# A change to a kernel

A Trainium2 kernel in Tile. Each change is traced through the code before it is run; then its result is given, and at the end why.

## The inputs

The reference program's inputs, by name, type and shape:

~~~text
x: float32 [12500, 64]
src: int32 [212500]
dst: int32 [212500]
edge_attr_8: float32 [212500, 8]
edge_type_16: int32 [212500]
L0_gnn_weight: float32 [16, 64, 64]
L1_gnn_W1: float32 [136, 64]
L1_gnn_b1: float32 [64]
L1_gnn_W2: float32 [64, 64]
L1_gnn_b2: float32 [64]
~~~

## The kernel

This version passes the check below. Parts that the changes do not touch are left out, as marked.

~~~python
from contextlib import ExitStack, contextmanager
import numpy as np
import concourse.bacc as bacc
import concourse.bass as bass
import concourse.tile as tile
from concourse import mybir
from concourse._compat import with_exitstack
from concourse.bass_utils import run_bass_kernel_spmd
from concourse.masks import make_identity, make_upper_triangular
F32 = mybir.dt.float32
BF16 = mybir.dt.bfloat16
I32 = mybir.dt.int32
# ... lines 13 to 18 left out
P = 128
N = 12500
D = 64
R = 16
# ... lines 23 to 43 left out
BS = 2
AHEAD2 = BS * P
# ... lines 46 to 62 left out
PMAX = max(b - a for a, b in zip(UPTO, UPTO[1:]))
# ... lines 64 to 80 left out
L2_Z, L2_HID, L2_PE, L2_ADD = (3, 1), (4, 1), (6, 1), (9, 1)
BEGIN = 8
def turns(lag, n, early=lambda g: 0, before=0):
    most, least = lag
    of = {}
    for g in range(n):
        of.setdefault(max(early(g), g - before + max(least, min(most, most - (g - (n - 40)) // 4))), []).append(g)
    return of
NW = NB * P + W
SLACK = 2
SN = BS * P
NFIN = NB // BS + 1
BLOCKS = [(BS * k, BS) for k in range(NFIN - 2)] + [(NB - 2, 1), (NB - 1, 1)]
NREG = NFIN - 3
FIN = [8 * (k + 1) + SLACK - 1 for k in range(NREG)] + [384, 388, NGC - 1]
STEP = [sum(f < g for f in FIN) for g in range(NGC)]
FIN1 = [8 * (k + 1) + SLACK - 1 + SHIFT for k in range(NREG)] + [384 + SHIFT, 388 + SHIFT, NG1 - 1]
STEP1 = [sum(f < g for f in FIN1) for g in range(NG1)]
def bounds():
    least, most = [(0, 0)], [(0, 0)]
    for k in range(NFIN - 1):
        b0, nb = BLOCKS[k]
        end = (b0 + nb) * P
        x = (FIN1[k] + 1 - SHIFT) * G * P
        least.append((x + end, end))
        ahead = end + AHEAD - WT
        if x + ahead < E:
            most.append((x + ahead, ahead))
        assert FIN[k] + SHIFT == FIN1[k] and AHEAD - WT <= AHEAD2 - W
    most.append((RAWE, RAWE - NOT * P))
    most.append((RAWE - 1, SN + AHEAD - WT))
    for c in range(1, PARTS):
        most.append((c * P * ROW, c * P * ROW - UPTO[c] * P))
    least.append((P * LROW, FIRST_LOOPS * P))
    for q in range(1, KPARTS):
        least.append((q * P * KROW, LOOPS_UPTO[q]))
    return least, most
LEAST, MOST = bounds()
WE = W + EA
EARLY = 4
NBW = 6
RG = 8
# ... lines 123 to 128 stand in the diff
NSB = NS // SB
CH = 17
assert NSB % CH == 0
JT = -(-NS // P)
REC = 4 + EA
EL = EA + 1
def bc(ap, axis, n, shape):
    return ap.unsqueeze(axis).to_broadcast(shape)
@with_exitstack
def gnn_kernel(
    ctx: ExitStack, tc, x, src, dst, etype, attr, attr_k, rows_c, rows_d, rows_l, raw_c, raw_f, step_2, step_c, least, most, w_rel, w1, b1, w2, b2, out
):
    nc = tc.nc
    V, S, G_, T = nc.vector, nc.scalar, nc.gpsimd, nc.tensor
    keep = ctx.enter_context(tc.tile_pool(name="keep", bufs=1))
    dram = ctx.enter_context(tc.tile_pool(name="dram", bufs=1, space=DRAM))
    h_rows = dram.tile([NB * P, D], F32, name="h_rows")
    a_rows = dram.tile([NB * P, D], F32, name="a_rows")
    a_early = dram.tile([NB * P, D], F32, name="a_early")
    b_rows = dram.tile([NW, D], F32, name="b_rows")
    x_mid = dram.tile([NB * P, D], F32, name="x_mid")
    attr_c = dram.tile([EC * EA, 1], F32, name="attr_c")
    attr_l = dram.tile([NB * P * EL, 1], F32, name="attr_l")
    turned_c = dram.tile([NGC * G * EA, P], F32, name="turned_c")
    turned_l = dram.tile([NB * EL, P], F32, name="turned_l")
    src_e = dram.tile([EARLY * 2, 2 * P], I32, name="src_e")
    dst_l = dram.tile([NGC, G * P], BF16, name="dst_l")
    edges_c = dram.tile([EC * 2, 1], I32, name="edges_c")
    t_loop = dram.tile([NB * P, 1], F32, name="t_loop")
    ident = keep.tile([P, P], F32, name="ident")
    make_identity(nc, ident)
    iota_n = keep.tile([P, P], F32, name="iota_n")
    G_.iota(iota_n, pattern=[[1, P]], base=0, channel_multiplier=0, allow_small_or_imprecise_dtypes=True)
    eps = keep.tile([P, 1], F32, name="eps")
    V.memset(eps, EPS)
    tail = N - (NB - 1) * P
    flag = keep.tile([1, 1], I32, name="flag")
    NCK = 2 * PARTS + 2 * (2 + (PARTS - 2) // 2) + 4 + 10 * KPARTS + 3
    odds = keep.tile([P, NCK], F32, name="odds")
    V.memset(odds, 0.0)
    odds_of = iter([odds[:, k : k + 1] for k in range(NCK)])
    iota_s = keep.tile([P, RW], F32, name="iota_s")
# ... lines 171 to 173 left out
    def stats(pool, x_b, nb, name):
# ... lines 175 to 177 left out
        for k in range(nb):
            V.bn_stats(st[:, k, :], x_b[:, k, :])
# ... lines 180 to 189 left out
        V.scalar_tensor_tensor(h, h, 0.0, bc(rs, 2, D, shape), op0=ALU.max, op1=ALU.mult)
# ... lines 191 to 196 left out
        for k, nb in enumerate(FRONT):
# ... lines 198 to 204 left out
    def front(pool, xf):
        for k, nb in enumerate(FRONT):
            j0 = sum(FRONT[:k])
            x_b = xf[:, j0 : j0 + nb, :]
            mv, rs = stats(pool, x_b, nb, "r")
# ... lines 210 to 212 left out
            for k in range(on_s):
                S.activation(x_b[:, k, :], x_b[:, k, :], AF.Relu, bias=off[:, k : k + 1], scale=rs[:, k : k + 1])
            if on_s < nb:
                v = slice(on_s, nb)
                shape = [P, nb - on_s, D]
                V.tensor_tensor(x_b[:, v, :], x_b[:, v, :], bc(mv[:, v, 0], 2, D, shape), op=ALU.subtract)
                V.scalar_tensor_tensor(x_b[:, v, :], x_b[:, v, :], 0.0, bc(rs[:, v], 2, D, shape), op0=ALU.max, op1=ALU.mult)
            nc.sync.dma_start(h_rows.rearrange("(p j) c -> p j c", p=P)[:, j0 : j0 + nb, :], x_b)
            yield last
    def in_order():
        with ExitStack() as c2:
            own = c2.enter_context(tc.tile_pool(name="own", bufs=1))
            land = c2.enter_context(tc.tile_pool(name="land", bufs=14))
# ... lines 226 to 243 left out
            V_, S_, T_, Q_, P_ = (InOrder(e) for e in (V, S, T, nc.sync, G_))
# ... lines 245 to 251 left out
            def first_of(rows, Q):
                d = prep.tile([P // 2, 2], I32, name="r_first")
                Q.dma_start(d, rows[:, 0, :1].rearrange("(h p) o -> p (h o)", h=2))
# ... lines 255 to 299 left out
            hid_l = [own.tile([P, BS, DA], F32, name=f"hid_l{k}") for k in range(2)]
# ... lines 301 to 330 left out
                for b in (NB - 2, NB - 1):
                    Q_.dma_start(a_early[b * P : (b + 1) * P, :], zero)
                yield
            def rest(n):
                for _ in range(n):
                    yield
            def weights_of_attributes():
                for t in b_win:
                    Q_.dma_start(t[W:, :], w1[2 * D :])
                    yield
            def sources_of_last(of, pool):
                for g in of:
                    s_bc = pool.tile([P, G * P], I32, name="s_bc", bufs=1)
                    Q_.dma_start(s_bc, src_e[2 * g : 2 * g + 2, :].rearrange("r e -> (r e)").unsqueeze(0).to_broadcast([P, G * P]))
                    yield from rest(8)
                    for k in range(2):
                        V_.tensor_scalar(of_last[g][k], s_bc, last_n[:, k : k + 1], None, op0=ALU.is_equal)
                        yield
            of_last = []
            def places_of(c, psA):
                b0, nt = UPTO[c], UPTO[c + 1] - UPTO[c]
                n = nt // 2
                words = edges_c[2 * P * b0 : 2 * P * (b0 + nt), :]
                q = prep.tile([PMAX // 2, 2, P, 2], I32, name="t_in")
                f = prep.tile([PMAX // 2, 1], I32, name="p_f", bufs=1)
                d = prep.tile([PMAX // 2, 2, P], F32, name="p_d", bufs=1)
                o = prep.tile([PMAX // 2, 2, P], BF16, name="p_o", bufs=1)
                Q_.dma_start(q[:n], words.rearrange("(r i e w) o -> r i e (w o)", i=2, e=P, w=2))
                to = words.rearrange("(g y) o -> g (y o)", y=2 * G * P)[:, 1:2]
                Q_.dma_start(f[:n], to.unsqueeze(1).to_broadcast([n // 2, 2, 1]))
                Q_.dma_start(first_row[:, b0 // G : (b0 + nt) // G], to.rearrange("g o -> o g"))
                yield from rest(12)
                V_.tensor_tensor(d[:n], q[:n, :, :, 1], f[:n].unsqueeze(2).to_broadcast([n, 2, P]), op=ALU.subtract)
                yield
                V_.tensor_single_scalar(next(odds_of)[:n], d[:n, 1, P - 1 :], float(W), op=ALU.is_ge)
                V_.tensor_copy(o[:n], d[:n])
                Q_.dma_start(dst_l[b0 // G : (b0 + nt) // G, :].rearrange("g (h e) -> (g h) e", h=2), o[:n].rearrange("r i e -> r (i e)"))
                if c == 0:
                    e = prep.tile([EARLY * 2, 2, P], I32, name="p_e", bufs=1)
                    V_.tensor_single_scalar(e, q[: EARLY * 2, :, :, 0], SRC - 1, op=ALU.bitwise_and)
                    Q_.dma_start(src_e[:, :], e.rearrange("r i e -> r (i e)"))
                yield from take(bank)
# ... lines 373 to 379 stand in the diff
            def load_halves(to, t, q, w, n, at=0):
                for h in range(2):
                    of = bass.AP(
                        tensor=t.tensor,
                        offset=t.offset + ((q * P + h) * KROW + at) * w,
                        ap=[[2 * KROW * w, P // 2], [1, n * w]],
                    )
                    Q_.dma_start(to[h * P // 2 : (h + 1) * P // 2], of)
            def first_halves(q):
                f = prep.tile([P // 2, 2], I32, name="r_first")
                Q_.dma_start(f, bass.AP(tensor=dst.tensor, offset=dst.offset + q * P * KROW, ap=[[2 * KROW, P // 2], [KROW, 2]]))
                return f
            def wide(mask, shape):
                return mask.unsqueeze(len(shape) - 1).to_broadcast(shape)
            KA = max(KWIN * EA, KLOOP // 2 * EL, 7 * (LWIN + 1))
            def big():
                return prep.tile([P, KA], I32, name="k_a", bufs=1)
            def shifted(a, v, n, w, piece, keep, psA, slow=0):
                e = 0
                while e < w - n:
                    m = min(432, w - n - e)
                    move = psA.tile([P, 512], I32, name="move", bufs=1)[:, :m]
                    V_.tensor_single_scalar(move, v[:, e + n : e + n + m], n, op=ALU.bitwise_and)
                    for i in range(0, m, piece):
                        k = min(piece, m - i)
                        V_.copy_predicated(
                            a[:, e + i : e + i + k],
                            wide(move[:, i : i + k], [P, k, a.shape[2]]),
                            a[:, e + n + i : e + n + i + k],
                        )
                        yield from rest(1 + slow)
                    if keep:
                        V_.copy_predicated(v[:, e : e + m], move, v[:, e + n : e + n + m])
                    e += m
            def kept(q, psA):
                firsts = first_halves(q)
                d = prep.tile([P, KWIN + 1], I32, name="k_d", bufs=1)
                a = big()[:, : KWIN * EA]
                load_halves(d, dst, q, 1, KWIN + 1)
                load_halves(a.bitcast(F32), attr, q, EA, KWIN)
                d0 = prep.tile([P, 1], F32, name="k_d0")
                few = prep.tile([P, 1], F32, name="k_few")
# ... lines 422 to 434 left out
                V_.tensor_single_scalar(next(odds_of), past[:, KWIN - 1 : KWIN], float(KWIN - 1 - KCL), op=ALU.is_gt)
                V_.tensor_single_scalar(few, past[:, KROW : KROW + 1], float(KROW - KCL), op=ALU.is_lt)
                V_.scalar_tensor_tensor(next(odds_of), d[:, KROW : KROW + 1], float(N), few, op0=ALU.is_lt, op1=ALU.mult)
# ... lines 438 to 446 left out
                closed.append(q)
            closed, found, turned_upto = [], [], [0]
            def loop_attrs(q, psA):
# ... lines 450 to 463 left out
                for h in range(2):
# ... lines 465 to 483 left out
                    V_.scalar_tensor_tensor(
                        gaps, few, float(IN_SUB), few, op0=ALU.is_gt, op1=ALU.mult, accum_out=next(odds_of)
                    )
                    yield
                    V_.scalar_tensor_tensor(
                        t[:, :own_e], ends[:, :own_e], -1.0, ends[:, :own_e], op0=ALU.add, op1=ALU.mult, accum_out=next(odds_of)
# ... lines 490 to 492 left out
                    V_.scalar_tensor_tensor(
                        t[:, :own_e], t[:, :own_e], 1.0, ends[:, :own_e], op0=ALU.mult, op1=ALU.mult, accum_out=next(odds_of)
                    )
                    yield
                    if h:
                        V_.tensor_single_scalar(next(odds_of), past[:, KROW - w : KROW - w + 1], float(KLN), op=ALU.is_gt)
                        V_.tensor_single_scalar(low, past[:, w:], float(KLN), op=ALU.is_lt)
                        V_.scalar_tensor_tensor(next(odds_of), d[:, w:], float(N), low, op0=ALU.is_lt, op1=ALU.mult)
# ... lines 501 to 509 left out
                    )
                    yield
                    V_.tensor_tensor(v2f, bc(few, 2, IN_SUB, shape2), bc(iota_s[:, :IN_SUB], 1, m, shape2), op=ALU.is_gt)
                    V_.tensor_tensor(
                        v2[:, h * m * IN_SUB : (h + 1) * m * IN_SUB].rearrange("p (b j) -> p b j", j=IN_SUB),
                        v2f, bc(gaps, 2, IN_SUB, shape2), op=ALU.mult,
                    )
                    yield
                    a4 = a.rearrange("p (b e) c -> p b e c", e=SUB)
                    v3 = v.rearrange("p (b e) -> p b e", e=SUB)
                    for b0 in range(0, m, m // 2):
                        nb = m // 2
                        for k in range(4):
                            n = 1 << k
                            vb = v3[:, b0 : b0 + nb]
                            m3 = psA.tile([P, 512], I32, name="move", bufs=1)[:, : nb * SUB].rearrange("p (b e) -> p b e", e=SUB)
                            V_.tensor_single_scalar(m3, vb, n, op=ALU.bitwise_and)
                            for i0, i1 in ((0, nb // 2), (nb // 2, nb)):
                                V_.copy_predicated(
                                    a4[:, b0 + i0 : b0 + i1, : SUB - n],
                                    wide(m3[:, i0:i1, n:], [P, i1 - i0, SUB - n, EL]),
                                    a4[:, b0 + i0 : b0 + i1, n:],
                                )
                                yield from rest(1 + q)
                            if k < 3:
                                V_.copy_predicated(vb[:, :, : SUB - n], m3[:, :, n:], vb[:, :, n:])
                    S_.copy(
                        top[:, h * m * IN_SUB : (h + 1) * m * IN_SUB].rearrange("p (b j) c -> p b j c", j=IN_SUB),
                        a4[:, :, :IN_SUB].bitcast(F32),
                    )
                    yield
                for k in range(8):
                    yield from shifted(top.bitcast(I32), v2, 1 << k, nsub * IN_SUB, 114, k < 7, psA)
                yield from rest(POOL_AHEAD)
                yield from store(attr_l, to, top[:, :KLN].rearrange("p s c -> p (s c)"), rest, 8)
                found.append(q)
            def turn(of, t0, n, c, into, psA):
                t = prep.tile([P, P], F32, name="u_in", bufs=3)[:, : n * c]
                words = of[t0 * P * c : (t0 + n) * P * c, :]
                Q_.dma_start(
                    t.rearrange("p (t c) -> p t c", c=c), words.rearrange("(t p c) o -> p t (c o)", p=P, c=c)
                )
                yield
# ... lines 553 to 559 stand in the diff
                Q_.dma_start(into[t0 * c : (t0 + n) * c, :], o)
                yield
            def turn_all(of, b0, b1, c, into, psA):
                most = P // c
                parts = [turn(of, t, min(most, b1 - t), c, into, psA) for t in range(b0, b1, most)]
                for a in parts[:2]:
                    next(a)
                for a, ahead in zip(parts, parts[2:] + [iter(())] * 2):
                    next(ahead, None)
                    yield from rest(2)
                    yield from a
            def turns_of_attrs(psA):
                for q in range(KPARTS):
                    while len(found) <= q:
                        yield
                    yield from turn_all(attr_l, LOOPS_UPTO[q] // P, LOOPS_UPTO[q + 1] // P, EL, turned_l, psA)
                    turned_upto[0] = LOOPS_UPTO[q + 1] // P
                for q in range(KPARTS):
                    while len(closed) <= q:
                        yield
                    yield from turn_all(attr_c, UPTO[4 * q], UPTO[4 * q + 4], EA, turned_c, psA)
            def attrs(psA):
                for q in range(KPARTS):
                    yield from loop_attrs(q, psA)
                for q in range(KPARTS):
                    yield from kept(q, psA)
            def compact(c, rows, V, rest):
                row, win, cl = (ROW, WIN, CL) if c < 2 else (ROW2, WIN2, CL2)
                d0 = prep.tile([P, 1], F32, name="c_d0")
                few = prep.tile([P, 1], F32, name="c_few")
                rows, firsts = rows
                at = prep.tile([P // 2, 2], F32, name="c_at")
                to = prep.tile([P // 2, 2], I32, name="c_to")
                f = prep.tile([P, 3, WIN2 + 1], F32, name="c_f", bufs=1)[:, :, : win + 1]
                v = prep.tile([P, WIN2], I32, name="c_v", bufs=1)[:, :win]
                move = prep.tile([P, WIN2], I32, name="c_move", bufs=1)[:, :win]
                w = prep.tile([P, CL2, 2], I32, name="c_out", bufs=1)[:, :cl]
                dst_w, src_w, typ_w = rows[:, 0, :], rows[:, 1, :win], rows[:, 2, :win]
                past, m, word = f[:, 0, :], f[:, 1, :win], f[:, 2, :win]
                V.tensor_copy(d0, dst_w[:, :1])
                V.tensor_scalar(past, dst_w, d0, None, op0=ALU.subtract)
                yield
                V.tensor_tensor(m, past[:, 1:], past[:, :win], op=ALU.is_equal)
# ... lines 603 to 610 left out
                V.tensor_single_scalar(next(odds_of), past[:, win - 1 : win], float(win - 1 - cl), op=ALU.is_gt)
                V.tensor_single_scalar(few, past[:, row : row + 1], float(row - cl), op=ALU.is_lt)
                V.scalar_tensor_tensor(
                    next(odds_of), dst_w[:, row : row + 1], float(N), few, op0=ALU.is_lt, op1=ALU.mult
# ... lines 615 to 630 left out
            def store(table, to, rows, rest, pause=16):
                for half in range(2):
                    P_.indirect_dma_start(
                        out=table[:, :],
                        out_offset=bass.IndirectOffsetOnAxis(ap=to[:, half : half + 1], axis=0),
                        in_=rows[half * P // 2 : (half + 1) * P // 2],
                        in_offset=None,
                    )
                    yield from rest(pause)
            raw_code = own.tile([P, RAWT], F32, name="raw_code")
            raw_places = own.tile([1, RAWT], I32, name="raw_places")
            def codes_raw():
# ... lines 643 to 661 left out
                V_.scalar_tensor_tensor(bad, d, float(WT), d, op0=ALU.is_ge, op1=ALU.mult, accum_out=next(odds_of))
# ... lines 663 to 692 left out
            def loops(q, rows, pauses=(8, 16)):
                d0 = prep.tile([P, 1], F32, name="l_d0")
                few = prep.tile([P, 1], F32, name="l_few")
                rows, firsts, f = rows
# ... lines 697 to 699 left out
                dst_w, src_w, typ_w = rows[:, 0, :], rows[:, 1, :LWIN], rows[:, 2, :LWIN]
# ... lines 701 to 714 left out
                own_w = slice(0, LROW)
                V_.scalar_tensor_tensor(
                    typ[:, own_w], ends[:, own_w], -1.0, ends[:, own_w], op0=ALU.add, op1=ALU.mult, accum_out=next(odds_of)
# ... lines 718 to 721 left out
                V_.scalar_tensor_tensor(
                    typ[:, own_w], typ[:, own_w], 1.0, ends[:, own_w], op0=ALU.mult, op1=ALU.mult, accum_out=next(odds_of)
                )
                V_.tensor_single_scalar(next(odds_of), past[:, LROW : LROW + 1], float(LN), op=ALU.is_gt)
                V_.tensor_single_scalar(few, past[:, LWIN:], float(LN), op=ALU.is_lt)
                V_.scalar_tensor_tensor(next(odds_of), dst_w[:, LWIN:], float(N), few, op0=ALU.is_lt, op1=ALU.mult)
# ... lines 728 to 740 left out
                stored.append(q)
# ... lines 742 to 753 left out
            def codes(c, q, row, psA, V, S, T, rest):
# ... lines 755 to 776 left out
                V.tensor_single_scalar(next(odds_of)[:n], most[:n], float(WT), op=ALU.is_ge)
# ... lines 778 to 795 left out
                turned = psA.tile([P, 2, 2, PMAX // 2], F32, name="hT", bufs=1)
                for k, t in enumerate((sf, d)):
                    for i in range(2):
                        T.transpose(turned[:, k, i, :n], t[:, i, :], ident[:n, :n])
                    yield
                yield from rest(2)
                V.tensor_copy(src_c[:, b0 : b0 + nt].rearrange("p (r i) -> p i r", i=2), turned[:, 0, :, :n])
                S.copy(code[:, :nt].rearrange("p (r i) -> p i r", i=2), turned[:, 1, :, :n])
                bank.clear()
                yield
            bank = []
            def take(bank):
                while bank:
                    yield
                bank.append(1)
            def gather(table, idx, g, last, first=0):
                t = land.tile([P, G, D], F32, name="rows")
                tiles = [i for i in range(G) if first <= g * G + i < last]
                for i in tiles:
                    k = g * G + i
                    P_.indirect_dma_start(
                        out=t[:, i, :],
                        out_offset=None,
                        in_=table,
                        in_offset=bass.IndirectOffsetOnAxis(ap=idx[:, k : k + 1], axis=0),
                    )
                return t, tiles[-1] + 1
            def relations(code, k, n):
                off = wk.tile([P, G, RW], BF16, name="off_r")
                oh = wk.tile([P, G, RW], F32, name="oh_r", bufs=L1_PE[0] + 2)
                for i in range(n):
                    S_.activation(off[:, i, :], iota_s, AF.Abs, bias=code[:, k + i : k + i + 1])
                S_.activation(oh[:, :n, :], off[:, :n, :], AF.Relu, bias=1.0, scale=-1.0)
                return oh
            def windows(row, k, top, engine, n=RG):
                with behind(engine.engine):
                    _, vals = nc.values_load_multi_w_load_instructions(
                        row[0:1, k : k + n],
                        engines=(engine.engine.engine,),
                        min_val=0,
                        max_val=top,
                        skip_runtime_bounds_check_because="no less than 0, and no more than the last place",
                    )
                return vals
# ... lines 840 to 846 stand in the diff
                x_b = wk.tile([P, BS, D], F32, name="x_b", bufs=2)[:, :nb]
                rows = slice(b0 * P, (b0 + nb) * P)
                if b0 == NB - 1:
                    V_.memset(x_b, 0.0)
                    Q_.dma_start(x_b[:tail, 0], x[b0 * P :])
                else:
                    Q_.dma_start(x_b, x[rows].rearrange("(b p) d -> p b d", p=P))
                if long:
# ... lines 855 to 861 stand in the diff
                            by_d[k * D : (k + 1) * D, :],
                            lhsT=wrel[:, r + k, :],
                            rhs=t[:, r + k, : nb * P],
                            start=(r == 0),
                            stop=(r + 2 == RH),
# ... lines 867 to 879 stand in the diff
                mv = wk.tile([P, nb, 2], F32, name="s_mv")
                rs = wk.tile([P, 2, nb], F32, name="s_rs")
                h = wk.tile([P, nb, D], F32, name="s_h")
                for i in range(nb):
                    V_.bn_stats(st[:, i, :], x_b[:, i, :])
                for i in range(nb):
                    V_.bn_aggr(mv[:, i, :], st[:, i, :])
# ... lines 887 to 903 stand in the diff
                    pab = psA.tile([P, 2, D], F32, name="pab", bufs=2)
                    T_.matmul(
                        pab.rearrange("p s d -> p (s d)"),
                        lhsT=hT[i * D : (i + 1) * D, :],
                        rhs=w1ab[i * D : (i + 1) * D].rearrange("i k o -> i (k o)"),
                        start=True,
# ... lines 910 to 916 stand in the diff
                    V_.tensor_tensor(ab[:, 1, i, :], pab[:, 1, :], b1_bc, op=ALU.add)
                rows = slice(b0 * P, (b0 + nb) * P)
                for t, to in [(a, a_early)] * (b0 < NB - 2) + [(a, a_rows), (ab[:, 1, :nb, :], b_rows)]:
# ... lines 920 to 925 stand in the diff
                yield from some(tables[k % 2], AHEAD if k else 0, b0, n, psA)
            def some(t, at, b0, n, psA):
                if n <= 0:
                    return
                rows = slice(b0 * P, (b0 + n) * P)
                h = prep.tile([P, BS, D], F32, name="b_h", bufs=3)
                rel = prep.tile([P, BS * P], F32, name="b_rel", bufs=3)
                Q_.dma_start(h[:, :n], h_rows[rows, :].rearrange("(b p) d -> p b d", p=P))
                for i in range(n):
                    b = b0 + i
                    if b < FIRST_LOOPS:
                        assert stored
                        of = t_loop[b * P : (b + 1) * P, :].rearrange("n o -> o n")
                    else:
                        assert b < turned_upto[0], (b, turned_upto)
                        of = turned_l[b * EL + EA : b * EL + EL, :]
                    Q_.dma_start(rel[:, i * P : (i + 1) * P], of.to_broadcast([P, P]))
                yield from rest(12)
                yield from take(bank)
                turned = psA.tile([P, BS * P], F32, name="hT", bufs=1)
                for i in range(n):
                    for half in range(2):
                        T_.matmul(
                            turned[half * D : (half + 1) * D, i * P : (i + 1) * P],
                            lhsT=h[:, i],
                            rhs=ident,
# ... lines 952 to 958 stand in the diff
                        rel[:, : n * P],
                        rsel[:, r : r + 1],
                        turned[:, : n * P],
                        op0=ALU.is_equal,
                        op1=ALU.mult,
                    )
                    if r + 1 == RH:
                        bank.clear()
                    yield
            def verdict(psA):
                lim = prep.tile([1, 2, 2, max(len(LEAST), len(MOST))], I32, name="v_lim", bufs=1)
                bad_l = prep.tile([1, max(len(LEAST), len(MOST))], F32, name="v_bad_l", bufs=1)
                count = prep.tile([P, 1], F32, name="v_count", bufs=1)
                one = prep.tile([P, 1], F32, name="v_one", bufs=1)
                Q_.dma_start(lim[:, 0, :, : len(LEAST)], least.unsqueeze(0))
                Q_.dma_start(lim[:, 1, :, : len(MOST)], most.unsqueeze(0))
                V_.memset(one, 1.0)
                yield from rest(8)
                while len(closed) < KPARTS:
                    yield
                V_.tensor_scalar(first_row, first_row, 0.0, float(N), op0=ALU.max, op1=ALU.min)
                V_.tensor_tensor(place_row, first_row, place_row, op=ALU.subtract)
                yield
                V_.tensor_scalar(place_row, place_row, 0.0, float(SN + AHEAD2 - W), op0=ALU.max, op1=ALU.min)
                for k, (n, op) in enumerate(((len(LEAST), ALU.is_lt), (len(MOST), ALU.is_gt))):
                    V_.scalar_tensor_tensor(
                        bad_l[:, :n], lim[:, k, 0, :n], 0.0, lim[:, k, 1, :n], op0=ALU.add, op1=op,
                        accum_out=next(odds_of)[:1],
                    )
                assert not list(odds_of)
                V_.tensor_single_scalar(odds, odds, 0.0, op=ALU.not_equal)
                V_.tensor_reduce(count, odds, axis=AX.X, op=ALU.add)
                yield from rest(4)
                all_p = psA.tile([1, 1], F32, name="pab", bufs=2)
                T_.matmul(all_p, lhsT=one, rhs=count, start=True, stop=True)
                yield from rest(4)
                V_.tensor_copy(flag, all_p)
                yield
            def chain(*parts):
                for part in parts:
                    yield from part
            def prepare(c, psA):
                if c < 2 or c % 2 == 0:
                    rows = load_rows(c, Q_)
                    yield from rest(6)
                    yield from compact(c, rows, V_, rest)
# ... lines 1005 to 1020 left out
            def first_layer(psA, loops_0):
                first_loops = loops(0, loops_0, (12, 4))
                for _ in range(16):
                    next(first_loops)
                first_begin = []
                open_step, coming, fresh = iter(()), iter(()), iter(())
# ... lines 1027 to 1033 left out
                more = chain(codes_raw(), *(rows_raw(k) for k in range(RAWG // 2)))
# ... lines 1035 to 1051 left out
                def add(a, i):
                    k = a * G + i
                    if i < n_of[a] and not left_out(a, i):
# ... lines 1055 to 1059 left out
                        to = tables[STEP1[a] % 2][:, :, bass.ds(at.pop(k), WT)]
                        V_.tensor_tensor(to, to, pa_of[a][:, i, :].rearrange("p (r n) -> p r n", r=RH), op=ALU.add)
                at = {}
                for it in range(NG1 - RAWG + L1_ADD[1]):
                    g = it + RAWG
                    if g < NG1:
                        k = (g - SHIFT) * G
                        if it == 0 or k in UPTO:
                            c = sum(k >= b for b in UPTO[1:])
                            for _ in coming:
                                next(fresh, None)
                                next(turning, None)
                                next(aside, None)
                            coming = beside_part(c, psA)
                        rows_of[g], n_of[g] = gather(h_rows[:, :], src_c, g - SHIFT, NTC, NOT)
                    for g in of_oh.get(it, []):
                        of, k, _ = part_of(g)
                        oh_of[g] = relations(of[0], k, n_of[g])
                    if it < BEGIN:
                        for _ in range(G):
                            next(first_loops, None)
                        for _ in range(2):
                            next(more, None)
                        if it == BEGIN - 2:
                            for _ in first_loops:
                                pass
                            for _ in more:
                                pass
                            first_begin = [begin(0, psA), some(tables[0], SN, BS, 1, psA), begin(1, psA)]
                            for part in first_begin:
                                next(part)
                        if it == BEGIN - 1:
                            for _ in chain(*first_begin):
                                pass
                    now, adds = of_pe.get(it, []), of_add.get(it, [])
                    for g in now:
                        pa_of[g] = psA.tile([P, G, HW], F32, name="pa", bufs=3)
                    for j in range(max(len(now), len(adds))):
                        for i in range(G):
                            if j < len(now) and i < n_of[now[j]] and not left_out(now[j], i):
                                products(now[j], i)
                            if j >= len(adds):
                                continue
                            a = adds[j]
# ... lines 1104 to 1109 stand in the diff
                                next(aside, None)
                            next(turning, None)
                        if j < len(adds) and adds[j] in FIN1:
# ... lines 1113 to 1118 stand in the diff
                            if k + 1 < NFIN:
# ... lines 1120 to 1126 stand in the diff
                for _ in chain(aside, turning):
# ... lines 1128 to 1133 stand in the diff
                mids[k] = wk2.tile([P, BS, D], F32, name="x_r", bufs=3)[:, :nb]
                Q_.dma_start(mids[k], x_mid[b0 * P : (b0 + nb) * P, :].rearrange("(b p) d -> p b d", p=P))
            loaded = {}
            def load_own(b):
                ab = wk2.tile([P, 2, BS, D], F32, name="o_ab", bufs=2)
                at = wk2.tile([EA, BS, P], F32, name="o_at", bufs=2)
                rows = slice(b * P, (b + BS) * P)
                for k, t in enumerate((a_rows, b_rows)):
                    Q_.dma_start(ab[:, k], t[rows, :].rearrange("(b p) d -> p b d", p=P))
                Q_.dma_start(at, turned_l[b * EL : (b + BS) * EL, :].rearrange("(t c) e -> c t e", c=EL)[:EA])
                loaded[b] = ab, at
            def own_edges(b, t, col, ps):
                ab, at = loaded.pop(b)
                h = hid_l[b // BS % 2]
                both = ps.tile([P, 2 * BS * P], F32, name="po", bufs=1)
                po = both[:, BS * P :][:, : BS * D].rearrange("p (b d) -> p b d", d=D)
                for i in range(BS):
                    T_.matmul(po[:, i, :], lhsT=at[:, i, :], rhs=w1c, start=True, stop=True)
                yield
                V_.tensor_tensor(ab[:, 0], ab[:, 0], po, op=ALU.add)
                V_.tensor_tensor(ab[:, 0], ab[:, 0], ab[:, 1], op=ALU.add)
                S_.activation(h[:, :, :D], ab[:, 0], AF.Relu)
                yield
                pl = both[:DA, : BS * P]
                for i in range(BS):
                    T_.matmul(pl[:, i * P : (i + 1) * P], lhsT=h[:, i, :], rhs=ident, start=True, stop=True)
                yield
                V_.tensor_copy(t[:, col : col + BS * P], pl)
                if b + BS < NB:
                    load_own(b + BS)
                yield
            def results(k, ps):
                (b0, nb), t = BLOCKS[k], sums[k % 2]
                if k + 2 < NFIN:
                    load_mid(k + 2)
                po = ps.tile([P, 2 * BS * P], F32, name="po", bufs=1)[:, : BS * D].rearrange("p (b d) -> p b d", d=D)
                for i in range(nb):
                    T_.matmul(po[:, i, :], lhsT=t[:, i * P : (i + 1) * P], rhs=w2b, start=True, stop=True)
                if nb == BS:
                    yield from rest(3)
                o = wk2.tile([P, BS, D], F32, name="o", bufs=3)
                V_.tensor_tensor(o[:, :nb, :], po[:, :nb, :], mids.pop(k), op=ALU.add)
                if nb == BS:
# ... lines 1177 to 1183 left out
                if k + 2 < NFIN:
                    b = BLOCKS[k + 2][0] + BS
# ... lines 1186 to 1190 left out
            def second_layer(ps):
# ... lines 1192 to 1196 left out
                open_step = chain(
                    own_edges(0, sums[0], 0, ps), own_edges(BS, sums[0], AHEAD2, ps), own_edges(2 * BS, sums[1], AHEAD2, ps)
# ... lines 1199 to 1202 left out
                for it in range(NGC + L2_ADD[1]):
                    g = it
                    if g < NGC:
# ... lines 1206 to 1221 left out
                        if n:
                            bw = b_win[g % NBW]
                            Q_.dma_start(bw[:W, :], b_rows[bass.ds(at_b.pop(g), W), :])
                            if g == 1:
                                for _ in range(2, EARLY):
                                    t = wk2.tile([P, 2, G * P], F32, name="of_last", bufs=EARLY - 2)
                                    of_last.append([t[:, k] for k in range(2)])
                                for _ in sources_of_last(range(2, EARLY), wk2):
                                    pass
                            if g % 2 == 0:
                                np_ = min(2, NGC - g)
                                cols = slice(g % RB * G * P, (g % RB + np_) * G * P)
# ... lines 1234 to 1250 left out
                    for g in of_z.get(it, []):
                        n = n_of[g]
                        if n:
                            hid_of[g] = wk2.tile([P, G, D], F32, name="z", bufs=3)
                            V_.tensor_tensor(hid_of[g][:, :n, :], pz_of.pop(g)[:, :n, :], a_of.pop(g)[:, :n, :], op=ALU.add)
# ... lines 1256 to 1268 left out
                    for g in of_pe.get(it, []):
                        n = n_of[g]
                        if n:
# ... lines 1272 to 1274 left out
                            r, o = hid_of.pop(g), oh_of.pop(g)
                            for i in range(n):
                                T_.matmul(pa_of[g], lhsT=r[:, i, :], rhs=o[:, i, :], start=(i == 0), stop=(i == n - 1))
                    next(open_step, None)
                    for g in of_add.get(it, []):
                        if n_of[g]:
                            if g % RG == 0:
                                at.update(enumerate(windows(place_row, g, SN + AHEAD2 - W, V_, min(RG, NGC - g)), g))
                            to = sums[STEP[g] % 2][:, bass.ds(at.pop(g), W)]
                            V_.tensor_tensor(to, to, pa_of.pop(g), op=ALU.add)
                        if g in FIN:
# ... lines 1286 to 1288 left out
                            if k + 1 < NFIN:
                                n = BLOCKS[k][1] * P
# ... lines 1291 to 1294 left out
            with tc.tile_pool(name="own_ps1", bufs=1, space=PSUM) as psA:
                h_of = front(fr, xf)
                for _ in range(2):
                    next(h_of)
# ... lines 1299 to 1303 left out
                for _ in range(3):
                    next(h_of)
# ... lines 1306 to 1314 left out
                wk = c3.enter_context(tc.tile_pool(name="first_wk", bufs=2))
# ... lines 1316 to 1321 left out
    def in_any_order():
        with ExitStack() as c0:
# ... lines 1324 to 1337 left out
            with ExitStack() as c1:
                big = c1.enter_context(tc.tile_pool(name="p1big", bufs=1))
                wk = c1.enter_context(tc.tile_pool(name="p1wk", bufs=2))
# ... lines 1341 to 1433 left out
                def relation_products(b):
# ... lines 1435 to 1451 left out
                    rows = wk.tile([P, R * D], F32, name="rows", bufs=3)
                    V.tensor_copy(rows[:, :half], pr[:, :half])
                    S.copy(rows[:, half:], pr[:, half:])
                    nc.sync.dma_start(rel_rows[b * P : (b + 1) * P, :], rows)
                CB = 13
                n_batches = NT // OB
                for q in range(n_batches):
                    t0 = q * OB
                    if q % CB == 0:
                        cs = slice(t0, t0 + CB * OB)
                        at = wk.tile([P, CB * OB, EA], F32, name="at")
# ... lines 1463 to 1470 left out
                    slot = wk.tile([P, OB], F32, name="slot")
# ... lines 1472 to 1545 left out
            def block_offsets(sb, k, engine):
                w = (D, DA)[k]
                _, vals = nc.values_load_multi_w_load_instructions(
# ... lines 1549 to 1552 left out
                    skip_runtime_bounds_check_because="clamped to the last block where it is made",
                )
                return vals
            with ExitStack() as c2:
                wk = c2.enter_context(tc.tile_pool(name="p2wk", bufs=2))
# ... lines 1558 to 1586 left out
            with ExitStack() as c3:
                wk = c3.enter_context(tc.tile_pool(name="p3wk", bufs=2))
# ... lines 1589 to 1616 left out
            with ExitStack() as c4:
                wk = c4.enter_context(tc.tile_pool(name="p4wk", bufs=2))
# ... lines 1619 to 1658 left out
            with ExitStack() as c5:
                wk = c5.enter_context(tc.tile_pool(name="p5wk", bufs=3))
# ... lines 1661 to 1683 left out
def kernel(x, src, dst, edge_attr_8, edge_type_16, L0_gnn_weight, L1_gnn_W1, L1_gnn_b1, L1_gnn_W2, L1_gnn_b2):
# ... lines 1685 to 1693 left out
    def rows(parts, row, width):
        order = np.arange(parts * P).reshape(parts, P // 2, 2).transpose(0, 2, 1).reshape(-1)
        at = order[:, None] * row + np.arange(width + 1)
# ... lines 1697 to 1700 left out
        at, limit = np.array(of, np.int32).T
        return np.stack([dst_p[at], limit.astype(dst_p.dtype)])
    arrays = {
# ... lines 1704 to 1709 left out
        "rows_c": rows(2, ROW, WIN),
        "rows_d": rows(PARTS // 2, ROW2, WIN2),
        "rows_l": rows(1, LROW, LWIN),
# ... lines 1713 to 1718 left out
        "step_2": np.array([BLOCKS[k][0] * P for k in STEP], np.int32),
        "step_c": np.repeat(np.array([BLOCKS[k][0] * P for k in STEP1[SHIFT:]], np.int32), G),
# ... lines 1721 to 1736 left out
~~~

## The check

Each version is built for the chip and then run in the instruction-level simulator with its race detector on. The run must end, and the outputs must be finite and agree with the reference within bounds. A version can fail by a data race, a semaphore race, a deadlock, NaN or inf, wrong values, a read of memory that it has not written, or a refusal by the build. The simulator fills memory that was never written with NaN and refuses most reads of bytes that still belong to an earlier tile. Tile gives a tile its slot at its first write; tiles of one tag take their slots in the order in which the code first writes them, while other ready work may be reordered; a deadlock over slots is found when the kernel is built. The race detector takes semaphore waits and drains, with what follows from them, as order. Queue order serves between TensorE's matmuls and transposes, except in the row-tile case below; on another engine it does not order a compute instruction's write after an earlier compute instruction's read, whatever the distance. It also counts as data races, when nothing orders them, two engines on one PSUM bank and 32-partition quadrant, reads included; two matmuls from different row tiles of one tiling mode into one bank and quadrant; and two Pool instructions in which different Q7 cores both read or both write the same 16 partitions, the cores being counted from each operand's start partition. A wait on an engine's compute instruction covers its earlier compute instructions. Most reads of SBUF or PSUM bytes last written under another tensor's name are refused, padding included.

## Change 1, to the kernel above

~~~diff
--- before.py
+++ after.py
@@ -123,6 +123,7 @@
 RB = 4
 NCH = 8
 POOL_AHEAD = 48
+PAUSE = 4
 NG = NT // P
 SB = 8
 NS = -(-((EP + NB * (P - 1)) // P) // SB) * SB
@@ -373,7 +374,7 @@
                 turned = psA.tile([P, 2, PMAX // 2], F32, name="hT", bufs=1)
                 for i in range(2):
                     T_.transpose(turned[:, i, :n], d[:n, i, :], ident[:n, :n])
-                yield from rest(2)
+                yield from rest(PAUSE)
                 S_.copy(local[:, b0 : b0 + nt].rearrange("p (r i) -> p i r", i=2), turned[:, :, :n])
                 bank.clear()
                 yield
@@ -553,7 +554,7 @@
                 yield from take(bank)
                 by_c = psA.tile([P, P], F32, name="hT", bufs=1)[: n * c]
                 T_.transpose(by_c, t, ident)
-                yield
+                yield from rest(PAUSE)
                 o = prep.tile([P, P], F32, name="u_out", bufs=2)[: n * c]
                 S_.copy(o, by_c)
                 bank.clear()
@@ -840,7 +841,8 @@
             def go_on(k):
                 n = BLOCKS[k][1] * P
                 S_.copy(tables[(k + 1) % 2][:, :, :AHEAD], tables[k % 2][:, :, n : n + AHEAD])
-            def finish(k, psA):
+            def finish(k_, psA):
+                k = k_
                 t = tables[k % 2]
                 b0, nb = BLOCKS[k]
                 long = nb == BS
@@ -855,7 +857,6 @@
                     yield from rest(2)
                 turned = psA.tile([P, BS * P + BS * D], F32, name="pT", bufs=1)
                 by_d = turned[:, : nb * P]
-                pT = turned[:, BS * P :].rearrange("p (b d) -> p b d", d=D)
                 for r in range(0, RH, 2):
                     for k in range(2):
                         T_.matmul(
@@ -867,13 +868,21 @@
                         )
                     if long:
                         yield from rest(2)
-                yield from rest(2)
+                tails.append(tail_of(k_, turned, x_b))
+            tails = []
+            def tail_of(k, turned, x_b):
+                b0, nb = BLOCKS[k]
+                pause = PAUSE if k < NREG - 1 else 2
+                rows = slice(b0 * P, (b0 + nb) * P)
+                by_d = turned[:, : nb * P]
+                pT = turned[:, BS * P :].rearrange("p (b d) -> p b d", d=D)
+                yield from rest(pause)
                 both = wk.tile([P, BS * P], F32, name="both", bufs=1)
                 S_.copy(both[:, : nb * P], by_d)
-                yield from rest(2)
+                yield from rest(pause)
                 for b in range(nb):
                     T_.matmul(pT[:, b, :], lhsT=both[:, b * P : (b + 1) * P], rhs=ident_2, start=True, stop=True)
-                yield from rest(2)
+                yield from rest(pause)
                 V_.tensor_tensor(x_b, x_b, pT[:, :nb, :], op=ALU.add)
                 Q_.dma_start(x_mid[rows, :].rearrange("(b p) d -> p b d", p=P), x_b)
                 st = wk.tile([P, nb, 6], F32, name="s_st")
@@ -887,17 +896,17 @@
                 yield
                 S_.activation(rs[:, 0, :], mv[:, :, 1], AF.Sqrt, bias=eps, scale=1.0)
                 V_.tensor_tensor(h, x_b, bc(mv[:, :, 0], 2, D, [P, nb, D]), op=ALU.subtract)
-                yield from rest(2)
+                yield from rest(pause)
                 V_.reciprocal(rs[:, 1, :], rs[:, 0, :])
                 V_.scalar_tensor_tensor(h, h, 0.0, bc(rs[:, 1, :], 2, D, [P, nb, D]), op0=ALU.max, op1=ALU.mult)
-                yield from rest(3)
+                yield from rest(max(3, pause))
                 hT_p = psA.tile([P, P], F32, name="pab", bufs=2)
                 rows = nb * D
                 T_.transpose(hT_p[:rows, :], h.rearrange("p k d -> p (k d)"), ident)
-                yield from rest(2)
+                yield from rest(pause)
                 hT = wk.tile([P, P], F32, name="hT")
                 S_.copy(hT[:rows, :], hT_p[:rows, :])
-                yield from rest(2)
+                yield from rest(pause)
                 ab = wk.tile([P, 2, BS, D], F32, name="ab")
                 pabs = []
                 for i in range(nb):
@@ -910,7 +919,7 @@
                         stop=True,
                     )
                     pabs.append(pab)
-                yield from rest(3)
+                yield from rest(max(3, pause))
                 a = ab[:, 0, :nb, :] if b0 < NB - 2 else a_last[:, b0 - NB + 2 :][:, :nb]
                 for i, pab in enumerate(pabs):
                     S_.copy(a[:, i, :], pab[:, 0, :])
@@ -920,6 +929,9 @@
                     Q_.dma_start(to[rows, :].rearrange("(b p) d -> p b d", p=P), t)
                 yield
             codes_of = {}
+            def tail_step():
+                if tails and next(tails[0], tails) is tails:
+                    tails.pop(0)
             def begin(k, psA):
                 b0 = BLOCKS[k][0] + (1 if k else 0)
                 n = min(b0 + 2, NB) - b0
@@ -952,7 +964,7 @@
                             start=True,
                             stop=True,
                         )
-                yield from rest(2)
+                yield from rest(PAUSE)
                 for r in range(RH):
                     V_.scalar_tensor_tensor(
                         t[:, r, at : at + n * P],
@@ -1104,6 +1116,7 @@
                             add(a, i)
                             for _ in range(1 if a <= FIN1[NREG - 1] else 2 if a <= FIN1[NFIN - 2] else 3):
                                 next(open_step, None)
+                                tail_step()
                             next(fresh, None)
                             next(coming, None)
                             if it >= BEGIN:
@@ -1113,6 +1126,9 @@
                             k = FIN1.index(adds[j])
                             for _ in open_step:
                                 pass
+                            if k >= NREG - 1:
+                                while tails:
+                                    tail_step()
                             for _ in fresh:
                                 next(coming, None)
                                 next(turning, None)
@@ -1120,7 +1136,7 @@
                                 go_on(k)
                             open_step = finish(k, psA)
                             if k + 2 < NFIN:
-                                fresh = chain(rest(14), begin(k + 2, psA))
+                                fresh = chain(rest(12), begin(k + 2, psA))
                 for _ in coming:
                     next(aside, None)
                     next(turning, None)
@@ -1128,6 +1144,8 @@
                     pass
                 for _ in open_step:
                     pass
+                while tails:
+                    tail_step()
             mids = {}
             def load_mid(k):
                 b0, nb = BLOCKS[k]
~~~

### Trace

**Step 1. The hunks in order.**
- Hunk 1 adds `PAUSE = 4`.
- Hunks 2 and 3 lengthen pauses between a transpose into PSUM tag `hT` (bufs=1) and the `S_.copy` that evacuates it.
- Hunk 4 renames the argument of `finish` to `k_`.
- Hunk 5 drops the `pT` view from `finish`; the PSUM tile of tag `pT` (bufs=1) stays.
- Hunk 6 ends `finish` with `tails.append(tail_of(k_, turned, x_b))`. The rest becomes `tail_of`, which holds `turned` (tag `pT`), `x_b` (bufs=2), `both` (bufs=1), `hT_p` and `pab`.
- Hunks 7 and 8 lengthen the tail's pauses.
- Hunk 9 adds `tail_step`, which advances only `tails[0]`.
- Hunk 10 lengthens a pause in `some` while `bank` is held.
- Hunk 11 calls `tail_step()` once after each `next(open_step, None)`.
- Hunk 12 drains the tails at a FIN1 group only `if k >= NREG - 1`.
- Hunk 13 changes `rest(14)` to `rest(12)` before `begin(k + 2, psA)`.
- Hunk 14 drains the tails at the end.

**Step 2. Hunks 1 to 3 and 10.** Could a longer pause admit a second user of `hT`? Those users do `yield from take(bank)` first, and `bank.clear()` follows the evacuation, so a longer pause only holds the bank longer. In `places_of` the `take` stands just before the transpose, and `some` clears at `r + 1 == RH`. The order over that bank is unchanged.

**Step 3. Names in the new generator.** Does `tail_of` have all it uses? `psA` is not an argument. It is bound by `with tc.tile_pool(name="own_ps1", ...) as psA` in `in_order`, the enclosing function, before any tail runs. `wk` is bound there too. Which pool `first_layer` receives stands in lines left out. `rows`, `by_d`, `pT`, `b0` and `nb` are computed anew. The inner `for k in range(2)` in `finish` overwrites `k`, but `k_` is what is handed on. Names are sound on the printed lines.

**Step 4. Operands.** Engines and memories of the tail's instructions are as before: PSUM is read by `S_` and `V_`, and matmuls write PSUM. Nothing new is illegal here.

**Step 5. Steps available per block.** `FIN1[k]` rises by 8 groups per regular block. G is 4: `src_e[2 * g : 2 * g + 2, :]` holds 2 rows of 2P and fills `[P, G * P]`. `add(a, i)` runs for every i in `range(G)`, and for `a <= FIN1[NREG - 1]` each is followed by one `next(open_step, None)` and one `tail_step()`. So 32 calls fall between two regular finishes. With N = 12500, NB is 98, NFIN is 50 and NREG is 47, so many blocks run at this rate.

**Step 6. Steps that a tail needs.** Below `NREG - 1`, `pause` is 4. Yields in order:
- 4 before `both`;
- 4 before the `pT` matmuls;
- 4 before the add into `x_b`;
- 1 after `bn_aggr`;
- 4 before `reciprocal`;
- `max(3, pause)` = 4 before the transpose;
- 4 before the copy into `hT`;
- 4 before the `pab` matmuls;
- 4 before the copies out;
- 1 at the end.

The sum is 34. The call that finds the generator exhausted and pops it is one more: `next(tails[0], tails) is tails` does not advance the next tail in that call. A tail therefore uses 35 calls, against 32 per block. The old body, pauses before the matmuls included, had 2 + 8 + 2 + 2 + 2 + 1 + 2 + 3 + 2 + 2 + 3 + 1 = 30 if RH is 8, and was drained by `for _ in open_step`. The new tails are not drained at regular blocks.

**Step 7. First trips, taking RH = 8 (its definition is left out).** Count calls from the creation of `finish(k)`. Calls 1 and 2 are the pause after `x_b`; call 3 creates `turned` and issues the first matmul. The later r trips are at calls 5, 7 and 9, and call 11 appends the tail, which gets its first step in that same call.
- k = 0: the tail starts at 11, issues the `pT` matmuls at its ninth call (19), and reads `pT` at its thirteenth (23). It is popped at 45.
- k = 1: appended at 43 on that count, it starts at 46, which is 14 in its own count.
- Generally tail k starts at 11 + 3k, writes `pT` at 19 + 3k and reads it at 23 + 3k, while `finish(k + 1)` first writes its own `pT` tile at 32 + 3 = 35.

**Step 8. Does the overlap matter at once?** At k = 4 the read falls at 35, after `next(open_step, None)` in that pass, so the new matmul stands before the old tile's last read. That alone is no cycle: the matmul on TensorE waits for a VectorE add whose input matmul, at 31, stands earlier on TensorE. The adds of `pa` between them on VectorE use products queued earlier by the lag. At k = 5 the `pT` matmuls are at 34, still ahead of 35.

**Step 9. The middle trip k = 6.** The tail's `pT` matmuls are at 19 + 18 = 37, and `finish(7)` issues its first matmul into a new `pT` tile at 35. Tag `pT` has one slot, and a tile is released only after all its accessors. So the matmul at 35 waits for tile 6 to be released, and tile 6 still needs the matmul `T_.matmul(pT[:, b, :], lhsT=both...)` at 37. Both go through `T_ = InOrder(T)`, so the second stands behind the first. Each waits for the other.

**Step 10. Could something break the cycle?** The drain has the guard `k >= NREG - 1`, that is 46, too late. A different RH moves only the starting offset: the surplus of 3 per block stays, and the crossing still comes well before block 46. The body of `InOrder` is left out, but its name and use fix the order on each engine. A later crossing exists as well: at k = 15 the `x_mid` store that reads `x_b` stands at 68, after the load of `finish(17)` into the same two-slot tag at 65, both on `Q_`.

**Step 11. Remaining places.** The end drain empties every tail before the second layer reads `x_mid`, `a_rows` and `b_rows`. `rest(12)` shifts `begin(k + 2)` by two steps, and `fresh` is still drained at the FIN1 group. Neither adds a fault.

**Step 12. Weighing.** The tails take 35 steps each where 32 are given, so they fall behind until a one-slot PSUM tag is asked for by an instruction queued ahead of the old tile's own writer. This does not depend on timing in the run and should be met while the slots are assigned. The forecast is a deadlock over the `pT` slot, found by the build.

Verdict before the run: it deadlocks (chance of passing: 8 in 100).

### Result

The version deadlocked.

~~~text
DeadlockException: Deadlock detected!
Tile rows_5343 (needed by I-5346, InstDMACopy from kernel.py::242) is waiting for a slot of tag 'rows' (without tag= or offset=, a tile's tag is its name) of pool 'land' (bufs=14); all of that tag's slots are held by rows_4567, rows_4622, rows_4696, rows_4748, rows_4813, rows_4867, rows_4928, rows_4967, rows_5028, rows_5071, rows_5144, rows_5185, rows_5241, rows_5286.
Tile pT_4735 (needed by I-4736, InstMatmult from kernel.py::242) is waiting for a slot of tag 'pT' (without tag= or offset=, a tile's tag is its name) of pool 'own_ps1' (bufs=1); all of that tag's slots are held by pT_4275.
Tile oh_r_4827 (needed by I-4832, InstActivation from kernel.py::242) is waiting for a slot of tag 'oh_r' (without tag= or offset=, a tile's tag is its name) of pool 'first_wk' (bufs=4); all of that tag's slots are held by oh_r_4581, oh_r_4636, oh_r_4710, oh_r_4762.
If the tiles on a line above must be live at the same time, raise bufs= for their tag or give some of them another tag.
  line 1751, in kernel: with tile.TileContext(nc) as tc:
~~~

## Trying a fix

Steps 6 and 9 found it: `pT_4735`, needed by matmul I-4736, waits for the one `pT` slot in `own_ps1`, held by `pT_4275`. The tails' 35 calls must fit into 32; only the tail's own `pause` needs shortening. The `rows` and `oh_r` lines likely follow.

~~~diff
--- before.py
+++ after.py
@@ -873,5 +873,5 @@
             def tail_of(k, turned, x_b):
                 b0, nb = BLOCKS[k]
-                pause = PAUSE if k < NREG - 1 else 2
+                pause = PAUSE - 1 if k < NREG - 1 else 2
                 rows = slice(b0 * P, (b0 + nb) * P)
                 by_d = turned[:, : nb * P]
~~~

Eight pauses of 3 and two single yields make 26, so a tail is popped on its 27th call, inside 32. With RH likely 8, it runs over calls 11 to 37 and reads `pT` at 20, before the next tile's matmul at 35 and the next tail at 43. No backlog forms for `pT` or `x_b`. Other pauses and buffer counts stay as built. The remaining risk is a fault that the deadlock hid, perhaps around `pab` in left-out interleaving; it weighs less than the closed count. Chance of passing: 85 in 100.

The patched version passed the check.

The run confirms that the shortened tails build and pass, though not on a chip; the call numbers still rest on RH = 8, and the fault feared around `pab` did not appear. It cures the fault and adds no order. It gives up one step of each of the eight lengthened pauses in a regular tail, so the two written `max(3, pause)` return to their old 3. The overlap with the next `finish` stays, and no other place needs mending.

## Why change 1 failed

A tile of a `bufs=1` tag must have had all its accesses before the next tile's first write can proceed, so on an in-order queue none of the old tile's own instructions may stand behind that write. The rule comes from the message and the way Tile releases slots; that `T_` keeps code order is read from the name `InOrder`.

Before the change the tail was part of `finish`, and `for _ in open_step` emptied it before the next `finish` was made.

On a chip. The build stops while the instructions are being ordered, so no program exists and nothing reaches a chip.

The trace in hindsight. The forecast before the first run was right. Steps 5 to 9 decided it, and they hold on a recount. The crossing of `x_b` in step 10 is real but already begins at k = 14, where the load at call 65 precedes the store in the same pass; the patched version lacks it, since a store then falls at call 20. Step 2 rests partly on left-out lines for `codes`, and step 7 on the unseen RH. The message settles that `pT` belongs to pool `own_ps1`, which step 3 left open. Which k stalled first stays open.

To carry over. When a generator's later half is moved to a queue advanced one step per call, count the yields plus the exhausting call against the calls given per period; any surplus accumulates, unless the queue is drained in between, until a tile is requested while every slot of its tag is held by a tile with in-order instructions still behind that request.
